# Rescheduling the near form of the gin1 pass: count-piece loads and products, one-hot production ahead of its step, spread-out unit adds, and a two-turn loop body on three engines

A Trainium2 kernel in raw Bass, reviewed for correctness before it was run.

## The reference

~~~python
import numpy as np
import jax
import jax.numpy as jnp
def _softmax(x, axis=-1):
    return jax.nn.softmax(x, axis=axis)
def _gelu(x):
    return jax.nn.gelu(x, approximate=True)
def _silu(x):
    return jax.nn.silu(x)
def _sigmoid(x):
    return jax.nn.sigmoid(x)
def _layernorm(x, axis=-1, eps=1e-05):
    m = jnp.mean(x, axis=axis, keepdims=True)
    v = jnp.var(x, axis=axis, keepdims=True)
    return (x - m) / jnp.sqrt(v + eps)
def _scatter_add(tgt, idx, src, axis=0):
    return tgt.at[idx].add(src)
def _segment_sum(src, seg, n):
    return jax.ops.segment_sum(src, seg, n)
kernel_name = 'mk_gnn_resnorm_d4_gnn_r8_8b0f88'
def setup_inputs(seed: int=0):
    np.random.seed(seed)
    _w = jnp.asarray
    def _rec_inputs():
        import jax
        import jax.numpy as jnp
        _gk = jax.random.key(seed)
        x = -0.0005121 + 1.001 * jax.random.normal(jax.random.fold_in(_gk, 1), (12500, 32), jnp.float32)
        _s = jax.random.randint(jax.random.fold_in(_gk, 2), (100000,), 0, 12500, jnp.int32)
        _d = jax.random.randint(jax.random.fold_in(_gk, 3), (100000,), 0, 12500, jnp.int32)
        _loop = jnp.arange(12500, dtype=jnp.int32)
        src = jnp.concatenate([_s, _d, _loop])
        dst = jnp.concatenate([_d, _s, _loop])
        _o = jnp.argsort(dst, stable=True)
        src = src[_o]
        dst = dst[_o]
        edge_attr_3 = jax.random.uniform(jax.random.fold_in(_gk, 11), (212500, 3), jnp.float32, 0.0, 1)
        return (x, src, dst, edge_attr_3)
    x, src, dst, edge_attr_3 = _rec_inputs()
    def _L0_gnn_setup():
        import jax, jax.numpy as jnp
        import numpy as np
        N = 12500
        E = 200000
        IN_C, HID_C, OUT_C = (32, 64, 32)
        def _gin_conv(x, src, dst, W_a, b_a, W_b, b_b):
            agg = jax.ops.segment_sum(x[src], dst, num_segments=N)
            h = agg + x
            h = jax.nn.relu(h @ W_a + b_a)
            return h @ W_b + b_b
        key = jax.random.key(seed)
        ks = jax.random.split(key, 10)
        x = jax.random.normal(ks[0], (N, IN_C), dtype=jnp.float32)
        edge_index = jax.random.randint(ks[1], (2, E), 0, N, dtype=jnp.int64)
        def lin(k, fan_in, fan_out):
            kw, kb = jax.random.split(k)
            bound = 1.0 / np.sqrt(fan_in)
            W = jax.random.uniform(kw, (fan_in, fan_out), minval=-bound, maxval=bound, dtype=jnp.float32)
            b = jax.random.uniform(kb, (fan_out,), minval=-bound, maxval=bound, dtype=jnp.float32)
            return (W, b)
        W1, b1 = lin(ks[2], IN_C, HID_C)
        W2, b2 = lin(ks[3], HID_C, HID_C)
        W3, b3 = lin(ks[4], HID_C, HID_C)
        W4, b4 = lin(ks[5], HID_C, OUT_C)
        return {'x': x, 'edge_index': edge_index, 'W1': W1, 'b1': b1, 'W2': W2, 'b2': b2, 'W3': W3, 'b3': b3, 'W4': W4, 'b4': b4}
    _L0_gnn_all = _L0_gnn_setup()
    _L0_gnn_in = {k: v for k, v in _L0_gnn_all.items() if k in ('W1', 'b1', 'W2', 'b2', 'W3', 'b3', 'W4', 'b4')}
    del _L0_gnn_all
    def _L1_gnn_setup():
        import jax, jax.numpy as jnp
        import numpy as np
        K = 2
        N_NODES = 12500
        N_EDGES = 200000
        D_FEAT = 32
        key = jax.random.key(seed)
        k1, k2 = jax.random.split(key)
        x = jax.random.normal(k1, (N_NODES, D_FEAT), dtype=jnp.float32)
        edge_index = jax.random.randint(k2, (2, N_EDGES), 0, N_NODES, dtype=jnp.int32)
        return {'x': x, 'edge_index': edge_index}
    _L1_gnn_all = _L1_gnn_setup()
    _L1_gnn_in = {k: v for k, v in _L1_gnn_all.items() if k in ()}
    del _L1_gnn_all
    def _L2_gnn_setup():
        import jax, jax.numpy as jnp
        import numpy as np
        N = 6250
        E = 200000
        C = 32
        KS = 4
        DIM = 3
        K3 = KS ** DIM
        NEG = 0.01
        EPS = 1e-05
        _BITS = np.array([[s >> d & 1 for d in range(DIM)] for s in range(2 ** DIM)], dtype=np.int32)
        def _basis(edge_attr):
            v = edge_attr * (KS - 1)
            lo = jnp.floor(v)
            f = v - lo
            lo = lo.astype(jnp.int32)
            bits = jnp.asarray(_BITS)
            idx = jnp.clip(lo[:, None, :] + bits[None], 0, KS - 1)
            w = jnp.where(bits[None] == 1, f[:, None, :], 1.0 - f[:, None, :])
            basis = jnp.prod(w, axis=-1)
            wi = idx[..., 0] + KS * idx[..., 1] + KS * KS * idx[..., 2]
            return (basis, wi)
        def _sconv(x, src, dst, basis, wi, W, R, b):
            n = x.shape[0]
            z = jnp.einsum('nc,kco->nko', x, W)
            msg = jnp.zeros((src.shape[0], W.shape[2]), x.dtype)
            for s in range(basis.shape[1]):
                msg = msg + basis[:, s, None] * z[src, wi[:, s]]
            agg = jax.ops.segment_sum(msg, dst, num_segments=n)
            cnt = jax.ops.segment_sum(jnp.ones((dst.shape[0],), x.dtype), dst, num_segments=n)
            agg = agg / jnp.clip(cnt, 1.0)[:, None]
            return agg + x @ R + b
        def _bn(x, g, be):
            mu = x.mean(0)
            var = x.var(0)
            return (x - mu) * jax.lax.rsqrt(var + EPS) * g + be
        def _leaky(x):
            return jnp.where(x >= 0, x, NEG * x)
        key = jax.random.key(seed)
        ks = jax.random.split(key, 32)
        inp = {'patch_embs': jax.random.normal(ks[0], (N, C), jnp.float32), 'edge_index': jax.random.randint(ks[1], (2, E), 0, N, jnp.int32), 'edge_attr': jax.random.uniform(ks[2], (E, DIM), jnp.float32)}
        i = 3
        for l in (1, 2, 3):
            inp[f'W{l}'] = jax.random.normal(ks[i], (K3, C, C), jnp.float32) * 0.05
            i += 1
            inp[f'R{l}'] = jax.random.normal(ks[i], (C, C), jnp.float32) * 0.1
            i += 1
            inp[f'b{l}'] = jnp.zeros((C,), jnp.float32)
            inp[f'g{l}'] = jnp.ones((C,), jnp.float32)
            inp[f'be{l}'] = jnp.zeros((C,), jnp.float32)
        return inp
    _L2_gnn_all = _L2_gnn_setup()
    _L2_gnn_in = {k: v for k, v in _L2_gnn_all.items() if k in ('W1', 'R1', 'b1', 'g1', 'be1', 'W2', 'R2', 'b2', 'g2', 'be2', 'W3', 'R3', 'b3', 'g3', 'be3')}
    del _L2_gnn_all
    def _L3_gnn_setup():
        import jax, jax.numpy as jnp
        import numpy as np
        N_NODES = 6250
        DEG = 16
        N_HEAD = 4
        F_IN = 32
        F_OUT = 32
        key = jax.random.key(seed)
        k_h, k_w, k_fw, k_fb = jax.random.split(key, 4)
        h = jax.random.normal(k_h, (N_NODES, F_IN), dtype=jnp.float32)
        src = jnp.repeat(jnp.arange(N_NODES, dtype=jnp.int64), DEG)
        offs = (jnp.arange(DEG, dtype=jnp.int64) + 1) * 97
        dst = (src.reshape(N_NODES, DEG) + offs[None, :]).reshape(-1) % N_NODES
        edge_index = jnp.stack([src, dst], axis=0)
        gain = 1.414
        bound_w = gain * np.sqrt(6.0 / (F_IN + F_OUT))
        w = jax.random.uniform(k_w, (N_HEAD, F_IN, F_OUT), jnp.float32, -bound_w, bound_w)
        bound_fc = np.sqrt(1.0 / (2 * F_OUT))
        fc_w = jax.random.uniform(k_fw, (1, 2 * F_OUT), jnp.float32, -bound_fc, bound_fc)
        fc_b = jax.random.uniform(k_fb, (1,), jnp.float32, -bound_fc, bound_fc)
        bias = jnp.zeros((F_OUT,), jnp.float32)
        return {'h': h, 'edge_index': edge_index, 'w': w, 'fc_w': fc_w, 'fc_b': fc_b, 'bias': bias}
    _L3_gnn_all = _L3_gnn_setup()
    _L3_gnn_in = {k: v for k, v in _L3_gnn_all.items() if k in ('w', 'fc_w', 'fc_b', 'bias')}
    del _L3_gnn_all
    return {'x': x, 'src': src, 'dst': dst, 'edge_attr_3': edge_attr_3, 'L0_gnn_W1': _L0_gnn_in['W1'], 'L0_gnn_b1': _L0_gnn_in['b1'], 'L0_gnn_W2': _L0_gnn_in['W2'], 'L0_gnn_b2': _L0_gnn_in['b2'], 'L0_gnn_W3': _L0_gnn_in['W3'], 'L0_gnn_b3': _L0_gnn_in['b3'], 'L0_gnn_W4': _L0_gnn_in['W4'], 'L0_gnn_b4': _L0_gnn_in['b4'], 'L2_gnn_W1': _L2_gnn_in['W1'], 'L2_gnn_R1': _L2_gnn_in['R1'], 'L2_gnn_b1': _L2_gnn_in['b1'], 'L2_gnn_g1': _L2_gnn_in['g1'], 'L2_gnn_be1': _L2_gnn_in['be1'], 'L2_gnn_W2': _L2_gnn_in['W2'], 'L2_gnn_R2': _L2_gnn_in['R2'], 'L2_gnn_b2': _L2_gnn_in['b2'], 'L2_gnn_g2': _L2_gnn_in['g2'], 'L2_gnn_be2': _L2_gnn_in['be2'], 'L2_gnn_W3': _L2_gnn_in['W3'], 'L2_gnn_R3': _L2_gnn_in['R3'], 'L2_gnn_b3': _L2_gnn_in['b3'], 'L2_gnn_g3': _L2_gnn_in['g3'], 'L2_gnn_be3': _L2_gnn_in['be3'], 'L3_gnn_w': _L3_gnn_in['w'], 'L3_gnn_fc_w': _L3_gnn_in['fc_w'], 'L3_gnn_fc_b': _L3_gnn_in['fc_b'], 'L3_gnn_bias': _L3_gnn_in['bias']}
def reference(x, src, dst, edge_attr_3, L0_gnn_W1, L0_gnn_b1, L0_gnn_W2, L0_gnn_b2, L0_gnn_W3, L0_gnn_b3, L0_gnn_W4, L0_gnn_b4, L2_gnn_W1, L2_gnn_R1, L2_gnn_b1, L2_gnn_g1, L2_gnn_be1, L2_gnn_W2, L2_gnn_R2, L2_gnn_b2, L2_gnn_g2, L2_gnn_be2, L2_gnn_W3, L2_gnn_R3, L2_gnn_b3, L2_gnn_g3, L2_gnn_be3, L3_gnn_w, L3_gnn_fc_w, L3_gnn_fc_b, L3_gnn_bias):
    import jax
    import jax.numpy as jnp
    def _L0_gnn_ref(x, edge_index, W1, b1, W2, b2, W3, b3, W4, b4):
        import jax, jax.numpy as jnp
        import numpy as np
        N = 12500
        E = 200000
        IN_C, HID_C, OUT_C = (32, 64, 32)
        def _gin_conv(x, src, dst, W_a, b_a, W_b, b_b):
            agg = jax.ops.segment_sum(x[src], dst, num_segments=N)
            h = agg + x
            h = jax.nn.relu(h @ W_a + b_a)
            return h @ W_b + b_b
        src, dst = (edge_index[0], edge_index[1])
        h = jax.nn.relu(_gin_conv(x, src, dst, W1, b1, W2, b2))
        out = _gin_conv(h, src, dst, W3, b3, W4, b4)
        return out
    def _L1_gnn_ref(x, edge_index):
        import jax, jax.numpy as jnp
        import numpy as np
        K = 2
        N_NODES = 12500
        N_EDGES = 200000
        D_FEAT = 32
        n = x.shape[0]
        x = jax.nn.relu(x)
        loops = jnp.arange(n, dtype=edge_index.dtype)
        src = jnp.concatenate([edge_index[0], loops])
        dst = jnp.concatenate([edge_index[1], loops])
        deg = jax.ops.segment_sum(jnp.ones_like(src, dtype=x.dtype), dst, num_segments=n)
        dinv = jax.lax.rsqrt(jnp.maximum(deg, 1.0))
        norm = (dinv[src] * dinv[dst])[:, None]
        for _ in range(K):
            x = jax.ops.segment_sum(x[src] * norm, dst, num_segments=n)
        return x
    def _L2_gnn_ref(patch_embs, edge_index, edge_attr, W1, R1, b1, g1, be1, W2, R2, b2, g2, be2, W3, R3, b3, g3, be3):
        import jax, jax.numpy as jnp
        import numpy as np
        N = 6250
        E = 200000
        C = 32
        KS = 4
        DIM = 3
        K3 = KS ** DIM
        NEG = 0.01
        EPS = 1e-05
        _BITS = np.array([[s >> d & 1 for d in range(DIM)] for s in range(2 ** DIM)], dtype=np.int32)
        def _basis(edge_attr):
            v = edge_attr * (KS - 1)
            lo = jnp.floor(v)
            f = v - lo
            lo = lo.astype(jnp.int32)
            bits = jnp.asarray(_BITS)
            idx = jnp.clip(lo[:, None, :] + bits[None], 0, KS - 1)
            w = jnp.where(bits[None] == 1, f[:, None, :], 1.0 - f[:, None, :])
            basis = jnp.prod(w, axis=-1)
            wi = idx[..., 0] + KS * idx[..., 1] + KS * KS * idx[..., 2]
            return (basis, wi)
        def _sconv(x, src, dst, basis, wi, W, R, b):
            n = x.shape[0]
            z = jnp.einsum('nc,kco->nko', x, W)
            msg = jnp.zeros((src.shape[0], W.shape[2]), x.dtype)
            for s in range(basis.shape[1]):
                msg = msg + basis[:, s, None] * z[src, wi[:, s]]
            agg = jax.ops.segment_sum(msg, dst, num_segments=n)
            cnt = jax.ops.segment_sum(jnp.ones((dst.shape[0],), x.dtype), dst, num_segments=n)
            agg = agg / jnp.clip(cnt, 1.0)[:, None]
            return agg + x @ R + b
        def _bn(x, g, be):
            mu = x.mean(0)
            var = x.var(0)
            return (x - mu) * jax.lax.rsqrt(var + EPS) * g + be
        def _leaky(x):
            return jnp.where(x >= 0, x, NEG * x)
        src, dst = (edge_index[0], edge_index[1])
        basis, wi = _basis(edge_attr)
        x = _bn(_leaky(_sconv(patch_embs, src, dst, basis, wi, W1, R1, b1)) + patch_embs, g1, be1)
        x = _bn(_leaky(_sconv(x, src, dst, basis, wi, W2, R2, b2)) + x, g2, be2)
        x = _bn(_sconv(x, src, dst, basis, wi, W3, R3, b3) + x, g3, be3)
        return x
    def _L3_gnn_ref(h, edge_index, w, fc_w, fc_b, bias):
        import jax, jax.numpy as jnp
        import numpy as np
        N_NODES = 6250
        DEG = 16
        N_HEAD = 4
        F_IN = 32
        F_OUT = 32
        n_head, f_in, f_out = w.shape
        n = h.shape[0]
        src, dst = (edge_index[0], edge_index[1])
        hp = jnp.einsum('nf,hfo->hno', h, w)
        w_src = fc_w[0, :f_out]
        w_dst = fc_w[0, f_out:]
        a_src = jnp.einsum('hnf,f->hn', hp, w_src)
        a_dst = jnp.einsum('hnf,f->hn', hp, w_dst)
        e = a_src[:, src] + a_dst[:, dst] + fc_b[0]
        e = jax.nn.leaky_relu(e, negative_slope=0.2)
        seg_max = jax.ops.segment_max(e.T, src, num_segments=n)
        e = jnp.exp(e - seg_max.T[:, src])
        seg_sum = jax.ops.segment_sum(e.T, src, num_segments=n)
        att = e / seg_sum.T[:, src]
        msg = att[:, :, None] * hp[:, dst, :]
        agg = jax.vmap(lambda m: jax.ops.segment_sum(m, src, num_segments=n))(msg)
        out = agg.mean(axis=0) + bias
        return out
    edge_index = jnp.stack([src, dst])
    x = _layernorm(x + _L0_gnn_ref(x, edge_index, L0_gnn_W1, L0_gnn_b1, L0_gnn_W2, L0_gnn_b2, L0_gnn_W3, L0_gnn_b3, L0_gnn_W4, L0_gnn_b4), axis=-1)
    x = _layernorm(x + _L1_gnn_ref(x, edge_index), axis=-1)
    x = _layernorm(x + _L2_gnn_ref(x, edge_index, edge_attr_3, L2_gnn_W1, L2_gnn_R1, L2_gnn_b1, L2_gnn_g1, L2_gnn_be1, L2_gnn_W2, L2_gnn_R2, L2_gnn_b2, L2_gnn_g2, L2_gnn_be2, L2_gnn_W3, L2_gnn_R3, L2_gnn_b3, L2_gnn_g3, L2_gnn_be3), axis=-1)
    x = _layernorm(x + _L3_gnn_ref(x, edge_index, L3_gnn_w, L3_gnn_fc_w, L3_gnn_fc_b, L3_gnn_bias), axis=-1)
    return x
_drawn_inputs = setup_inputs
def setup_inputs(seed=0):
    import zlib
    import numpy as np
    out = dict(_drawn_inputs(seed))
    spreads = {'L2_gnn_b1': (0.0, 0.1),
     'L2_gnn_g1': (1.0, 0.2),
     'L2_gnn_be1': (0.0, 0.79),
     'L2_gnn_b2': (0.0, 0.299),
     'L2_gnn_g2': (1.0, 0.2),
     'L2_gnn_be2': (0.0, 0.8),
     'L2_gnn_b3': (0.0, 0.8),
     'L2_gnn_g3': (1.0, 0.2),
     'L2_gnn_be3': (0.0, 0.1),
     'L3_gnn_bias': (0.0, 0.1)}
    factors = {'L0_gnn_b3': 4.44, 'L2_gnn_W2': 3.702, 'L2_gnn_W3': 2.914}
    for name, (base, spread) in spreads.items():
        noise = np.random.default_rng([zlib.crc32(name.encode()), seed]).standard_normal(out[name].shape)
        drawn = base * np.exp(spread * noise) if base else spread * noise
        out[name] = jnp.asarray(drawn.astype(out[name].dtype))
    for name, factor in factors.items():
        out[name] = (out[name] * factor).astype(out[name].dtype)
    return out
~~~

## The kernel before

This version passed the check below.

Parts that the change does not touch are left out, as marked.

~~~python
from contextlib import ExitStack
import concourse.bass as bass
from concourse import mybir
F32 = mybir.dt.float32
BF16 = mybir.dt.bfloat16
F16 = mybir.dt.float16
I32 = mybir.dt.int32
ALU = mybir.AluOpType
ACT = mybir.ActivationFunctionType
AX = mybir.AxisListType
P = 128
N = 12500
C = 32
HID = 64
NT = -(-N // P)
NP = NT * P
LAST_ROWS = N - (NT - 1) * P
E = 212500
G = 16
TW = 12
GW = 144
SUB = 4
SUBS = G // SUB
AHEAD = 8
ET = 1664
RING = 4
TURNS = ET // (RING * G)
HALVES = RING * TURNS
WIN = P
BT = 7
BN = BT * P
QT = P // C
QUADS = (0, BT - QT)
BLOCKS = NT // BT
RCH = ET // P
LINEAR = ["gin1", "gin2", "gcn1", "gcn2"]
LW = 12
DT = 832
DENSE = {"gin1": 416, "gin2": 640, "gcn1": DT, "gcn2": DT}
UNIT = {"gin1": 32, "gin2": 40, "gcn1": 32, "gcn2": 32}
NEAR_TURNS = {"gin1": 13, "gin2": 8, "gcn1": 13, "gcn2": 13}
UPT = 2
PIECES = {"gin1": 2, "gin2": 2, "gcn1": 3, "gcn2": 3}
STEPS = 8
SPLIT1 = 3 * C + 1
OCT = 8
HIS = 11
NCH = 9
CODES = NCH * HIS * LW
GROUP = NCH * HIS * LW * OCT
KS = 4
K12 = KS * KS
BASIS = KS + K12
STARTS = (0, 352, 704, 1056, 1408)
SIZES = (384, 384, 384, 384, 256)
MOST = max(SIZES)
SEAM = 8
HEADS = 4
SCAL = 2 * HEADS
L3ROW = C + SCAL
BIG = 1.0e30
TABLE_PARTS = ((0, 25), (25, 50), (50, 75), (75, NT))
PARTS = len(TABLE_PARTS)
EPS = 1e-5
# ... lines 65 to 71 left out
class Signal:
    WAY = ["close"]
# ... lines 74 to 89 left out
def build(nc, x, src_tile, dst_tile, dst_base, half_base, src_row, dst_ext, attr_tile, gW1, gb1, gW2, gb2, gW3, gb3,
          gW4, gb4, sW, sR, sb_, sg, sbe, aw, fc_w, fc_b, abias, out):
    ctx = ExitStack()
    with ctx:
        def sb(name, shape, dt=F32):
            return ctx.enter_context(nc.sbuf_tensor(name, shape, dt))
        def sem(name):
            return ctx.enter_context(nc.semaphore(name))
        tab_h = nc.dram_tensor("tab_h", [NP, HID], F32).ap()
        tabs = {n: nc.dram_tensor(f"tab_{n}", [NP, C], F32).ap() for n in ("gcn1", "gcn2", "sp1", "sp2", "sp3")}
        tab_att = nc.dram_tensor("tab_att", [NP, L3ROW], F32).ap()
        basis_d = nc.dram_tensor("basis_d", [P, ET * BASIS], F32).ap()
        cnt_d = nc.dram_tensor("cnt_d", [NP], F32).ap()
        counts_d = nc.dram_tensor("counts_d", [DT // OCT, NCH, P, GROUP // NCH], BF16).ap()
        edge_rows = nc.dram_tensor("edge_rows", [P, ET * L3ROW], F32).ap()
        TABLE = {"gin1": x, "gin2": tab_h, "gcn1": tabs["gcn1"], "gcn2": tabs["gcn2"], "sp1": tabs["sp1"],
                 "sp2": tabs["sp2"], "sp3": tabs["sp3"], "collect": tab_att}
        ROW = {p: C for p in TABLE}
        ROW["gin2"], ROW["collect"] = HID, L3ROW
        PASSES = ["gin1", "gin2", "gcn1", "gcn2", "sp1", "sp2", "sp3", "collect", "apply"]
        SPLINE = ["sp1", "sp2", "sp3"]
# ... lines 111 to 263 left out
        ps = ctx.enter_context(nc.psum_tensor("ps", [P, 8, 512], F32))
# ... lines 265 to 269 left out
        AGGREGATES = [p for p in PASSES if p != "collect"]
# ... lines 271 to 314 left out
        basis_in = [sem("basis_in0"), sem("basis_in1")]
        gathered = {p: [sem(f"got_{p}{r}") for r in range(RING)] for p in TABLE if p not in SPLINE}
        quarter_in = [[sem(f"quarter_in{r}{s}") for s in range(SUBS)] for r in range(RING)]
        rows_in = [sem("rows_in0"), sem("rows_in1")]
# ... lines 319 to 337 left out
        NODE = ["gin1", "gin2", "gcn1", "gcn2", "sp1", "sp2", "sp3", "apply"]
        HIDDEN = ["gin1", "gin2"]
# ... lines 340 to 345 left out
        TURNED = ["x", "gin2", "gcn1", "sp1", "sp2", "sp3", "collect"]
        PROJ = ["sp1", "sp2", "sp3", "collect"]
# ... lines 348 to 359 left out
        LEADS = {"pe": [sums_ready, ut_ps, z_ready, mom_ps, agg_ps, out_ps, turned_ps, proj_ps, cturn_ps],
# ... lines 361 to 367 left out
        def two_ways(eng, rest, counters=()):
            eng.wait_ge(far_known, 1)
            is_far = eng.value_load(far_i[0:1, 0:1], min_val=0, max_val=1)
            before = [c[0] for c in counters]
            with eng.If(is_far == 0):
                Signal.WAY[0] = "close"
                rest(True)
            for c, n in zip(counters, before):
                c[0] = n
            with eng.Else():
                Signal.WAY[0] = "wide"
                rest(False)
            Signal.WAY[0] = "close"
        def ring_uses(p, close, r):
            n = 0
            for q in PASSES[:PASSES.index(p)]:
                ring = ring_of(q, close)
                n += (near_halves(q) if close else halves) // ring if r < ring else 0
            return n
        def piece_uses(p, r):
            return sum(c % PIECES[p] == r for c in range(NCH)) * units[p] if p == "gin1" else (
                units[p] * NCH // PIECES[p] if r < PIECES[p] else 0)
        def pieces_before(p):
            return [sum(piece_uses(q, r) for q in list(UNIT)[:list(UNIT).index(p)]) for r in range(3)]
        def gin1_subs(o):
            return [divmod(m, SUBS) for m in range(3 * o, 3 * o + 3)]
        def gin1_chunk(o, x, first):
            c = 3 * (o - (STEPS - 3)) + x if first else 2 * o + x if x < 2 else NCH
            return c if 0 <= c < NCH else None
        def gin1_loads(o, b, first):
            place = {(o, 3): [2 * o + 2], (o, 6): [2 * o + 3]}
            if first:
                place = {(4, 3): [0, 1], (5, 3): [2], (5, 6): [3], (6, 0): [4], (6, 3): [5], (6, 6): [6], (7, 0): [7],
                         (7, 3): [8]}
            return [c for c in place.get((o, b), []) if c < NCH]
        def moment_place(t):
            at_ = 256 * (t % 2)
            return ps[:, (t // 2) % SUB, at_:at_ + K12 * TW]
        def sums_bank(p, s):
            return 6 if p == "gin1" else 6 + s % 2
        def oh_near(p):
            return oh_near1 if p == "gin1" else oh_near2
        def near_plan(p):
            hpt = near_halves(p) // NEAR_TURNS[p]
            steps, left = [], [(j, s) for j in range(hpt) for s in range(SUBS)]
            for c in range(UPT * NCH):
                upto = (c + 1) * hpt * SUBS // (UPT * NCH)
                steps.append((divmod(c, NCH), [left.pop(0) for _ in range(upto - (hpt * SUBS - len(left)))]))
            return hpt, steps
        def hold(eng, name, s, value):
            eng.wait_ge(s, value)
            if name == "pool":
                eng.sem_inc(asked_pool, 1)
        def quarter_landed(eng, name, p, r, s, uses):
            hold(eng, name, quarter_in[r][s], uses * (16 * SUB) + 16 * SUB * TURNS * SPLINE.index(p))
# ... lines 423 to 428 left out
        def rows(p, r):
            w = {"gin1": C + 4, "apply": L3ROW}.get(p) or ROW[p]
            return work[:, r * G * w:(r + 1) * G * w].rearrange("p (t c) -> p t c", c=w)
        def one_hot_rows(p):
            return oh if p in SPLINE or p == "apply" else oh_rows
        def acc_rows(p):
            return {"gin1": C + 1, "gin2": HID, "apply": P}.get(p, C)
        def flat(bank, n, rows_=P):
            return ps[0:rows_, bank:bank + -(-n // 512), :].rearrange("p b n -> p (b n)")[:, 0:n]
        STORES = ["gin2", "gcn1", "gcn2", "sp1", "sp2", "sp3", "collect"]
        LOADS = [
# ... lines 440 to 459 left out
        def _(sp):
# ... lines 461 to 464 left out
            def store_table(p):
                n = STORES.index(p)
                src = {"gin2": tb_h, "gcn1": tb, "gcn2": tb, "collect": tb_att}.get(p, xc[:, :, :])
                for q, (t0, t1) in enumerate(TABLE_PARTS):
                    sp.wait_ge(table_ready, PARTS * n + q + 1)
                    sp.dma_start(TABLE[p].rearrange("(t p) c -> p t c", p=P)[:, t0:t1, :],
                                 src[:, t0:t1, :]).then_inc(stored, 16)
            def index_loads(p, close=True):
                near, ring = close and p in UNIT, ring_of(p, close)
                turns, hpt = (NEAR_TURNS[p], near_halves(p) // NEAR_TURNS[p]) if near else (TURNS, RING)
                first = DENSE[p] if near else 0
                if near and p == "gin1":
                    def load_idx(i, j):
                        r, use = j % ring, (hpt // ring) * i + j // ring
                        if not (isinstance(use, int) and use == 0):
                            sp.wait_ge(gathered[p][r], use * (16 * G))
                        sp.dma_start(idx[:, r, :],
                                     src_tile[:, bass.ds((hpt * i + j) * G + first, G)]).then_inc(idx_in[r], 16)
                    for j in range(ring):
                        load_idx(0, j)
# ... lines 485 to 641 left out
        def _(pe):
# ... lines 643 to 656 left out
            def turns_of_rows(p, k, s):
# ... lines 658 to 662 left out
                last.then_inc(ut_ps.sem, 1)
            def kernels_product(p, k, s, half):
                u = 2 * (SUBS * k + s) + half
                hold(pe, "pe", ut_ready.sem, ut_ready.done(p, SUBS * k + s))
# ... lines 667 to 675 left out
            def edge_pass(p):
                with pe.Fori(0, TURNS) as i:
                    for r in range(RING):
                        k, h = RING * i + r, r % 2
                        hold(pe, "pe", onehot_ready.sem, onehot_ready.done(p, k))
                        if p in SPLINE:
# ... lines 682 to 690 left out
                            message_sums(p, k, h, SUBS - 1)
                        elif p == "apply":
                            for s in range(SUBS):
                                hold(pe, "pe", u_ready.sem, u_ready.done(p, SUBS * k + s))
# ... lines 695 to 718 left out
            def piece_product(p, c, r, landed, sides):
                groups = UNIT[p] // OCT
                hold(pe, "pe", piece_in[r], landed * 16)
                for hi in range(HIS):
                    t = c * HIS + hi
                    if t >= NT:
                        continue
                    got = piece(p, r)[:, :, hi * OCT * LW:(hi + 1) * OCT * LW]
                    for part, m, bank, at_ in sides:
                        to = ps[0:m, bank, at_:at_ + UNIT[p] * LW].rearrange("p (g n) -> p g n", g=groups)
                        last = nc.tensor.matmul(to, part[:, t, 0:m], got, start=(t == 0), stop=(t == NT - 1))
                last.then_inc(piece_used.sem, 1)
            def near_gin1(p):
                hpt = near_halves(p) // NEAR_TURNS[p]
                def dense(unit, c):
                    if c == 0:
                        hold(pe, "pe", unit_added.sem, unit_added.done(p, adds[p] * unit - 1))
                    uses = (NCH + 1) // 2 if c % 2 == 0 else NCH // 2
                    piece_product(p, c, c % 2, unit * uses + (c // 2 + 1), [(parts1, SPLIT1, 7, 0)])
                def turn_(i, first=False):
                    for o in range(STEPS):
                        for x, (j, s) in enumerate(gin1_subs(o)):
                            k, h, r = hpt * i + j, j % 2, j % 3
                            if s == 0:
                                hold(pe, "pe", onehot_ready.sem, onehot_ready.done(p, k))
                                hold(pe, "pe", gathered[p][r], ((hpt // 3) * i + (j // 3 + 1)) * (16 * G))
                            near_sums(p, k, h, s, lambda q: rows(p, r)[:, s * SUB + q, 0:acc_rows(p)])
                            for b in range(3 * x, min(3 * x + 3, OCT)):
                                build_counts(OCT * (STEPS * i + o) + b, b)
                            c = gin1_chunk(o, x, first)
                            if c is not None:
                                dense(i, c)
                pe.wait_ge(parts_ready, 1)
                turn_(0, first=True)
                with pe.Fori(1, NEAR_TURNS[p]) as i:
                    turn_(i)
            def near_pass(p):
                hpt, steps = near_plan(p)
                npr, n_in = PIECES[p], pieces_before(p)
                pe.wait_ge(parts_ready, list(UNIT).index(p) + 1)
                with pe.Fori(0, NEAR_TURNS[p]) as i:
                    for c, ((u, ch), subs_) in enumerate(steps):
                        unit, r = UPT * i + u, c % npr
                        if ch == 0:
                            hold(pe, "pe", unit_added.sem, unit_added.done(p, adds[p] * (unit - 1) - 1))
                        sides = [(high_mid, P, 2 * u, 0), (low, HID, 2 * u + 1, 0)] if p == "gin2" else [(parts3g, 3 * C, u, 0)]
                        piece_product(p, ch, r, (UPT * NCH // npr) * i + (c // npr + 1 + n_in[r]), sides)
                        for j, s in subs_:
                            k, h, rr = hpt * i + j, j % 2, j % RING
                            if s == 0:
                                hold(pe, "pe", onehot_ready.sem, onehot_ready.done(p, k))
                                hold(pe, "pe", gathered[p][rr], ((hpt // RING) * i + (j // RING + 1)) * (16 * G))
                            near_sums(p, k, h, s, lambda q: rows(p, rr)[:, s * SUB + q, 0:acc_rows(p)])
            def moments(p):
                l = SPLINE.index(p)
                def times_kernels(k, h, part):
                    if part == 0:
                        hold(pe, "pe", mom_added.sem, mom_added.done(p, G * k - 1))
                        hold(pe, "pe", mom_zero.sem, mom_zero.done(p, k))
                        hold(pe, "pe", agg_added.sem, agg_added.done(p, k - 2))
# ... lines 779 to 781 left out
                    if part == K12 // SUBS - 1:
                        last.then_inc(agg_ps.sem, 1)
                with pe.Fori(0, HALVES // 2) as i:
                    for h in range(2):
                        k = 2 * i + h
                        for t in range(G):
# ... lines 788 to 796 left out
                            if t % 2 == 1:
                                last.then_inc(mom_ps.sem, 2)
                            if t >= AHEAD and t % 2 == 1:
                                times_kernels(k, h, (t - AHEAD) // 2)
                for part in range(SUBS):
                    times_kernels(HALVES, 0, part)
            def half_sums(p, q):
                first, n, before = chunk_halves(q)
                with pe.Fori(0, n // 2) as i:
                    for h in range(2):
                        k = 2 * i + (h + before)
# ... lines 808 to 966 left out
        def _(act):
# ... lines 968 to 978 left out
            def turn(name):
                with act.Fori(0, BLOCKS // 2) as i:
                    for h in range(2):
                        b = 2 * i + h
# ... lines 983 to 1007 left out
            def store_basis():
                with act.Fori(0, HALVES // 2) as i:
                    for h in range(2):
                        k = 2 * i + h
# ... lines 1012 to 1014 left out
            def store_counts():
                def load_piece(unit, c):
                    before = NCH * unit + (c - (2 if c >= 2 else 2 * c + 1))
                    hold(act, "act", piece_used.sem, piece_used.done("gin1", before))
                    if c == 0:
# ... lines 1020 to 1023 left out
                def load_attributes(k, h):
                    act.dma_start(attr[:, h, :, :].rearrange("p t d -> p (t d)"),
                                  attr_tile[:, bass.ds(k * (G * 3), G * 3)]).then_inc(attr_in[h], 16)
                def turn_(i, first=False, last=False):
                    for o in range(STEPS):
                        k, h = STEPS * i + o, o % 2
                        out_ = staged_counts[:, h, :].rearrange("p (q m t w) -> p q m t w", q=3, t=OCT, w=LW)
                        for b in range(OCT):
                            hold(act, "act", built.sem, built.done("gin1", OCT * k + b))
                            if b == 0:
                                hold(act, "act", counts_out[h], 16 * (STEPS // 2) * i + 16 * (o // 2 + 1))
                            nc.scalar.activation(out_[:, :, :, b, :],
                                                 ps[:, 3 * (b % 2):3 * (b % 2) + 3, 0:CODES // 3]
                                                 .rearrange("p q (m w) -> p q m w", w=LW), ACT.Copy).then_inc(evicted.sem, 1)
                            if b == 4:
                                act.wait_ge(bas_ready.sem, bas_ready.done("gin1", k))
                                act.dma_start(basis_d[:, bass.ds(k * (G * BASIS), G * BASIS)],
                                              bas[:, h, :, :].rearrange("p t k -> p (t k)")).then_inc(bas_out[h], 16)
                                if not (last and o >= STEPS - 2):
                                    load_attributes(k + 2, h)
                            for c in gin1_loads(o, b, first):
                                load_piece(i, c)
                        act.wait_ge(evicted.sem, evicted.done("gin1", OCT * k + OCT - 1))
                        act.dma_start(counts_d[bass.ds(k, 1), :, :, :].rearrange("g c p n -> p (g c) n"),
                                      staged_counts[:, h, :].rearrange("p (c n) -> p c n", c=NCH)).then_inc(counts_out[h], 16)
                    if not last:
                        for c in range(2):
                            load_piece(i + 1, c)
                for h in range(2):
                    load_attributes(h, h)
                turn_(0, first=True)
                with act.Fori(1, NEAR_TURNS["gin1"] - 1) as i:
                    turn_(i)
                turn_(NEAR_TURNS["gin1"] - 1, last=True)
            def load_counts(p):
                groups, npr = UNIT[p] // OCT, PIECES[p]
                with act.Fori(0, NEAR_TURNS[p]) as i:
                    for c in range(UPT * NCH):
                        u, ch = divmod(c, NCH)
                        hold(act, "act", piece_used.sem, piece_used.done(p, UPT * NCH * i + (c - npr)))
                        act.dma_start(piece(p, c % npr),
                                      counts_d[bass.ds((UPT * i + u) * groups, groups), ch, :, :]
                                      .rearrange("g p n -> p g n")).then_inc(piece_in[c % npr], 16)
            def copy_turned_rows(p):
                with act.Fori(0, HALVES // 2) as i:
                    for h in range(2):
                        for s in range(SUBS):
                            g = SUBS * (2 * i + h) + s
                            hold(act, "act", ut_ps.sem, ut_ps.done(p, g))
                            act.wait_ge(z_ready.sem, z_ready.done(p, 2 * (g - 2) + 1))
                            nc.scalar.activation(ut[:, s % 2, :, :].rearrange("p t n -> p (t n)"), ps[:, s % 2, :],
                                                 ACT.Copy).then_inc(ut_ready.sem, 1)
            def clear_moments(p):
                def clear(h):
                    return nc.scalar.activation(mom[:, h, :, :], zero[:, :].unsqueeze(2).broadcast_to([P, K12, GW + TW]), ACT.Copy)
                clear(1).then_inc(mom_zero.sem, 1)
                clear(0).then_inc(mom_zero.sem, 1)
                with act.Fori(0, HALVES // 2) as i:
                    for h in range(2):
                        k = 2 * i + h
                        hold(act, "act", agg_ps.sem, agg_ps.done(p, k))
                        clear(1 - h).then_inc(mom_zero.sem, 1)
            def collect():
                with act.Fori(0, TURNS) as i:
                    for r in range(RING):
                        k = RING * i + r
# ... lines 1090 to 1095 left out
            def collect_in_chunks():
# ... lines 1097 to 1122 left out
                for k in range(HALVES):
                    keep(k)
                    for job, q in late.get(k, []):
                        job(q)
            def chunk_turns(name, n):
                with act.Fori(0, n // 2) as i:
                    for h in range(2):
                        c = 2 * i + h
# ... lines 1131 to 1146 left out
            def rest(close):
# ... lines 1148 to 1153 left out
                if close:
                    for h in range(2):
                        act.wait_ge(counts_out[h], 16 * (1 + DT // OCT // 2))
                    load_counts("gin2")
                hidden("gin2")
# ... lines 1159 to 1183 left out
        def _(dve):
# ... lines 1185 to 1192 left out
            class TurnLink:
                def __init__(self, i, n):
                    self.i, self.n, self.k = i, n, 0
                def __call__(self, ins):
# ... lines 1197 to 1199 left out
                    dve.wait_ge(turn_chain, self.i * self.n + (turn_base[0] + self.k))
                def close(self, turns):
                    assert self.k == self.n
                    turn_base[0] += self.n * turns
# ... lines 1204 to 1279 left out
            def node_phase(p, close):
# ... lines 1281 to 1314 left out
                dve.wait_ge(out_done.sem, out_done.done(p, BLOCKS - 1))
            def make_basis(tl, i, h):
                hold(dve, "dve", attr_in[h], (i + 1) * 16)
                hold(dve, "dve", bas_out[h], i * 16)
# ... lines 1319 to 1336 left out
            def one_hots_ahead(p, k, h, s):
# ... lines 1338 to 1342 left out
                if s == SUBS - 1:
                    ins.then_inc(onehot_ready.sem, 1)
            def add_windows(p, k, s, firsts):
                m, g = acc_rows(p), SUBS * k + s
                hold(dve, "dve", sums_ready.sem, sums_ready.done(p, g))
                for q in range(SUB):
                    window = acc[0:m, bass.ds(firsts[s * SUB + q], WIN)]
                    dve.wait_ge(added.sem, added.done(p, SUB * g + q - 1))
                    v.tensor_tensor(window, window, ps[0:m, 6 + s % 2, q * WIN:(q + 1) * WIN], ALU.add)\
                     .then_inc(added.sem, 1)
            def weight_rows(p, k, h, r, s, close=False, uses=None):
                g, t0 = SUBS * k + s, s * SUB
                if close:
# ... lines 1356 to 1365 left out
                v.tensor_tensor(u0[:, s % 2, :, :].rearrange("p t (a c) -> p t a c", c=C),
                                rows(p, r)[:, t0:t0 + SUB, 0:C].unsqueeze(2).broadcast_to([P, SUB, 4, C]),
                                wts.unsqueeze(3).broadcast_to([P, SUB, 4, C]), ALU.mult).then_inc(u_ready.sem, 1)
            def messages(p, k, h, s, half, tl):
                u, t0 = 2 * (SUBS * k + s) + half, s * SUB + 2 * half
                z = ps[:, 2 + 2 * half:4 + 2 * half, :].rearrange("p t (k c) -> p t k c", c=C)
                dve.wait_ge(z_ready.sem, z_ready.done(p, u))
                v.tensor_tensor(zb[:, half, :, :, :], z,
                                bs[:, h, t0:t0 + 2, KS:].unsqueeze(3).broadcast_to([P, 2, K12, C]),
                                ALU.mult).then_inc(y_ready.sem, 1)
                dve.wait_ge(y_ready.sem, y_ready.done(p, u))
                v.tensor_reduce(msg[:, s % 2, 2 * half:2 * half + 2, :],
                                zb[:, half, :, :, :].rearrange("p t k c -> p t c k"),
                                axis=AX.X, op=ALU.add).then_inc(msg_ready.sem, 1)
            def edge_pass(p):
                if p in LINEAR:
                    for s in range(SUBS):
                        one_hots_ahead(p, 0, 0, s)
                with dve.Fori(0, TURNS) as i:
                    tl = TurnLink(i, 4 * RING) if p == "gin1" else None
                    for r in range(RING):
                        k, h = RING * i + r, r % 2
                        dve.load(regs, base[0:1, bass.ds(k * G, G)])
                        firsts = [dve.snap(r, min_val=0, max_val=N) for r in regs]
                        if p in SPLINE:
                            half_landed(dve, "dve", p, r, i + 1)
# ... lines 1392 to 1395 left out
                            for s in range(SUBS):
                                messages(p, k, h, s, 0, tl)
                                messages(p, k, h, s, 1, tl)
                                if s + 2 < SUBS:
                                    weight_rows(p, k, h, r, s + 2)
                                if s >= 1:
                                    add_windows(p, k, s - 1, firsts)
                            add_windows(p, k, SUBS - 1, firsts)
                        elif p == "apply":
                            one_hots(p, k, h)
                            hold(dve, "dve", rows_in[h], (2 * i + (r // 2 + 1)) * 16)
                            weight_rows(p, k, h, h, 0)
                            weight_rows(p, k, h, h, 1)
                            for s in range(SUBS):
                                add_windows(p, k, s, firsts)
                                if s + 2 < SUBS:
                                    weight_rows(p, k, h, h, s + 2)
                        else:
                            if p == "gin1":
                                make_basis(tl, 2 * i + r // 2, h)
                            for s in range(SUBS):
                                add_windows(p, k, s, firsts)
                                one_hots_ahead(p, k + 1, 1 - h, s)
                if p == "gin1":
                    tl.close(TURNS)
            def near_one_hots(p, k, h):
                hold(dve, "dve", sums_ready.sem, sums_ready.done(p, SUBS * (k - 2) + SUBS - 1))
                v.tensor_tensor(oh_near(p)[:, h, :, :], iota_f[:, 0:LW].unsqueeze(1).broadcast_to([P, G, LW]),
                                loc[:, bass.ds(k * G + DENSE[p], G)].unsqueeze(2).broadcast_to([P, G, LW]),
                                ALU.is_equal).then_inc(onehot_ready.sem, 1)
            def firsts_from(tile0, n):
                dve.load(regs[0:n], base[0:1, bass.ds(tile0, n)])
                return [dve.snap(reg, min_val=0, max_val=N) for reg in regs[0:n]]
            def add_near(p, k, s, firsts):
                m, g = acc_rows(p), SUBS * k + s
                hold(dve, "dve", sums_ready.sem, sums_ready.done(p, g))
                for q in range(SUB):
                    window = acc[0:m, bass.ds(firsts[q], LW)]
                    dve.wait_ge(added.sem, added.done(p, SUB * g + q - 1))
                    v.tensor_tensor(window, window, ps[0:m, sums_bank(p, s), q * LW:(q + 1) * LW], ALU.add)\
                     .then_inc(added.sem, 1)
            def code_one_hots(n, b):
                if b % SUB == 0:
                    hold(dve, "dve", built.sem, built.done("gin1", n - SUB - 1))
                    for q in range(SUB):
                        ins = v.tensor_scalar(lo_oh[:, (b // SUB) % 2, q, :], code_iota[:, 0:P],
                                              src_lo[:, bass.ds(n + q, 1)], None, ALU.is_equal)
                    ins.then_inc(lo_made.sem, 1)
                hold(dve, "dve", built.sem, built.done("gin1", n - 4))
                v.tensor_scalar(code_oh[:, b % 4, :], code_iota, code[:, bass.ds(n, 1)], None,
                                ALU.is_equal).then_inc(code_made.sem, 1)
            def near_gin1(p):
                hpt = near_halves(p) // NEAR_TURNS[p]
                tl_base = turn_base[0]
                def add_octs(unit, octs, n_added):
                    dve.wait_ge(added.sem, added.done(p, n_added - 1))
                    add_unit(p, unit, [(SPLIT1, 7, 0)], octs)
                    dve.wait_ge(unit_added.sem, unit_added.done(p, adds[p] * unit + OCT * (octs[-1] + 1) - 1))
                def turn_(i, tl, first=False):
                    for o in range(STEPS):
                        n = OCT * (STEPS * i + o)
                        for b in range(4):
                            code_one_hots(n + b, b)
                        make_basis(tl, (STEPS // 2) * i + o // 2, o % 2)
                        firsts = firsts_from(SUBS * SUB * hpt * i + (3 * SUB * o + DENSE[p]), 3 * SUB)
                        for x, (j, s) in enumerate(gin1_subs(o)):
                            k = hpt * i + j
                            add_near(p, k, s, firsts[SUB * x:SUB * (x + 1)])
                            if s == 0:
                                near_one_hots(p, k + 1, (j + 1) % 2)
                            if x < 2:
                                code_one_hots(n + 4 + 2 * x, 4 + 2 * x)
                                code_one_hots(n + 5 + 2 * x, 5 + 2 * x)
                        octs = {STEPS - 3: [0], STEPS - 2: [1], STEPS - 1: [2, 3]}.get(o, []) if not first else []
                        if octs:
                            add_octs(i, octs, SUB * (SUBS * hpt * i + 3 * (o + 1)))
                    if first:
                        add_octs(0, list(range(UNIT[p] // OCT)), SUB * SUBS * hpt)
                near_one_hots(p, 0, 0)
                tl = TurnLink(0, 4 * STEPS)
                turn_(0, tl, first=True)
                tl.close(1)
                with dve.Fori(1, NEAR_TURNS[p]) as i:
                    tl = TurnLink(i - 1, 4 * STEPS)
                    turn_(i, tl)
                tl.close(NEAR_TURNS[p] - 1)
            def add_unit(p, unit, sides, octs=None):
                octs = range(UNIT[p] // OCT) if octs is None else octs
                hold(dve, "dve", piece_used.sem, piece_used.done(p, NCH * unit + (NCH - 1)))
                for t0 in (oct_ * OCT for oct_ in octs):
                    firsts = firsts_from(unit * UNIT[p] + t0, OCT)
                    for t in range(OCT):
                        for e, (m, bank, from_) in enumerate(sides):
                            n = adds[p] * unit + (t0 + t) * len(sides) + e
                            at_ = from_ + (t0 + t) * LW
                            window = acc[0:m, bass.ds(firsts[t], LW)]
                            dve.wait_ge(unit_added.sem, unit_added.done(p, n - 1))
                            v.tensor_tensor(window, window, ps[0:m, bank, at_:at_ + LW], ALU.add)\
                             .then_inc(unit_added.sem, 1)
            def near_pass(p):
                hpt, steps = near_plan(p)
                turns = NEAR_TURNS[p]
                def add_octs(unit, u, octs, n_added):
                    dve.wait_ge(added.sem, added.done(p, n_added - 1))
                    add_unit(p, unit, [(P, 2 * u, 0), (HID, 2 * u + 1, 0)] if p == "gin2" else [(3 * C, u, 0)], octs)
                    dve.wait_ge(unit_added.sem, unit_added.done(
                        p, adds[p] * unit + adds[p] // UNIT[p] * OCT * (octs[-1] + 1) - 1))
                def turn_(i, first=False):
                    n_added = 0
                    for (u, ch), subs_ in steps:
                        if 1 <= ch <= UNIT[p] // OCT and not (first and u == 0):
                            add_octs(UPT * i + (u - 1), (u - 1) % UPT, [ch - 1], SUB * (SUBS * hpt * i + n_added))
                        for j, s in subs_:
                            k = hpt * i + j
                            add_near(p, k, s, firsts_from(k * G + (s * SUB + DENSE[p]), SUB))
                            if s == 0:
                                near_one_hots(p, k + 1, (j + 1) % 2)
                            n_added += 1
                dve.wait_ge(acc_clear, BLOCKS * list(UNIT).index(p))
                near_one_hots(p, 0, 0)
                turn_(0, first=True)
                with dve.Fori(1, turns) as i:
                    turn_(i)
                add_octs(UPT * turns - 1, UPT - 1, list(range(UNIT[p] // OCT)), added.events(p))
            def split_rows(p):
                if p == "gin1":
                    high, mid, lo = (parts1[:, :, q:q + C] for q in (0, C + 1, 2 * C + 1))
                    left, src = x_left, xn[:, :, :]
                    link(v.memset(parts1[:, :, C:C + 1], 1.0))
                elif p == "gin2":
                    dve.wait_ge(stored, 16 * PARTS)
                    high, mid, lo, left, src = (high_mid[:, :, 0:HID], high_mid[:, :, HID:], low, tb_h, tb_h)
# ... lines 1528 to 1535 left out
            def moments(p):
# ... lines 1537 to 1560 left out
                def add_aggregate(k, h):
# ... lines 1562 to 1565 left out
                    v.tensor_tensor(to, to, ps[0:C, 4 + h, 0:GW], ALU.add).then_inc(agg_added.sem, 1)
                def turn_(i, last):
                    for r in range(RING):
                        k, h, after = RING * i + r, r % 2, (r + 1) % RING
# ... lines 1570 to 1779 left out
            def rest(close):
# ... lines 1781 to 1786 left out
                if close:
# ... lines 1788 to 1797 left out
                    for h in range(2):
                        dve.wait_ge(counts_out[h], 16 * (1 + DT // OCT // 2))
                else:
                    edge_pass("gin1")
# ... lines 1802 to 1881 left out
def kernel(x, src, dst, edge_attr_3, L0_gnn_W1, L0_gnn_b1, L0_gnn_W2, L0_gnn_b2, L0_gnn_W3, L0_gnn_b3, L0_gnn_W4,
# ... lines 1883 to 1912 left out
    ap = {k[3:]: nc.dram_tensor(k, a.shape, mybir.dt.from_np(a.dtype), kind="ExternalInput").ap() for k, a in arrays.items()}
    out = nc.dram_tensor("out", (N, C), F32, kind="ExternalOutput").ap()
# ... lines 1915 to 1921 left out
~~~

## The change

The gin1 near pass builds count tiles, sums near edges and multiplies dense count pieces in one interleaved schedule. The change makes the vector engine produce the first four code one-hots of a step at the end of the previous step, and carries the last oct of each unit's adds into the next turn. To leave room for those adds, the tensor engine starts a unit's products later: one in step 0, then two per step, with the piece loads moved to match. The turn loops on the tensor, scalar and vector engines now hold two turns per trip.

~~~diff
--- before.py
+++ after.py
@@ -391,12 +391,17 @@
             return [sum(piece_uses(q, r) for q in list(UNIT)[:list(UNIT).index(p)]) for r in range(3)]
         def gin1_subs(o):
             return [divmod(m, SUBS) for m in range(3 * o, 3 * o + 3)]
         def gin1_chunk(o, x, first):
-            c = 3 * (o - (STEPS - 3)) + x if first else 2 * o + x if x < 2 else NCH
+            if first:
+                c = 3 * (o - (STEPS - 3)) + x
+            elif o == 0:
+                c = 0 if x == 1 else NCH
+            else:
+                c = 2 * o - 1 + x if x < 2 else NCH
             return c if 0 <= c < NCH else None
         def gin1_loads(o, b, first):
-            place = {(o, 3): [2 * o + 2], (o, 6): [2 * o + 3]}
+            place = {(0, 6): [2], (o, 3): [2 * o + 1], (o, 6): [2 * o + 2]}
             if first:
                 place = {(4, 3): [0, 1], (5, 3): [2], (5, 6): [3], (6, 0): [4], (6, 3): [5], (6, 6): [6], (7, 0): [7],
                          (7, 3): [8]}
             return [c for c in place.get((o, b), []) if c < NCH]
@@ -749,10 +754,11 @@
                             if c is not None:
                                 dense(i, c)
                 pe.wait_ge(parts_ready, 1)
                 turn_(0, first=True)
-                with pe.Fori(1, NEAR_TURNS[p]) as i:
-                    turn_(i)
+                with pe.Fori(0, NEAR_TURNS[p] // 2) as i:
+                    turn_(2 * i + 1)
+                    turn_(2 * i + 2)
             def near_pass(p):
                 hpt, steps = near_plan(p)
                 npr, n_in = PIECES[p], pieces_before(p)
                 pe.wait_ge(parts_ready, list(UNIT).index(p) + 1)
@@ -1051,10 +1057,12 @@
                             load_piece(i + 1, c)
                 for h in range(2):
                     load_attributes(h, h)
                 turn_(0, first=True)
-                with act.Fori(1, NEAR_TURNS["gin1"] - 1) as i:
-                    turn_(i)
+                with act.Fori(0, NEAR_TURNS["gin1"] // 2 - 1) as i:
+                    turn_(2 * i + 1)
+                    turn_(2 * i + 2)
+                turn_(NEAR_TURNS["gin1"] - 2)
                 turn_(NEAR_TURNS["gin1"] - 1, last=True)
             def load_counts(p):
                 groups, npr = UNIT[p] // OCT, PIECES[p]
                 with act.Fori(0, NEAR_TURNS[p]) as i:
@@ -1450,36 +1458,48 @@
                 def add_octs(unit, octs, n_added):
                     dve.wait_ge(added.sem, added.done(p, n_added - 1))
                     add_unit(p, unit, [(SPLIT1, 7, 0)], octs)
                     dve.wait_ge(unit_added.sem, unit_added.done(p, adds[p] * unit + OCT * (octs[-1] + 1) - 1))
-                def turn_(i, tl, first=False):
+                def turn_(i, tl, first=False, last=False):
                     for o in range(STEPS):
-                        n = OCT * (STEPS * i + o)
-                        for b in range(4):
-                            code_one_hots(n + b, b)
+                        n, n_added = OCT * (STEPS * i + o), SUB * SUBS * hpt * i + 3 * SUB * o
+                        if o == 0 and not first:
+                            add_octs(i - 1, [OCTS - 1], n_added)
+                        firsts = firsts_from(n_added + DENSE[p], 3 * SUB)
                         make_basis(tl, (STEPS // 2) * i + o // 2, o % 2)
-                        firsts = firsts_from(SUBS * SUB * hpt * i + (3 * SUB * o + DENSE[p]), 3 * SUB)
                         for x, (j, s) in enumerate(gin1_subs(o)):
                             k = hpt * i + j
                             add_near(p, k, s, firsts[SUB * x:SUB * (x + 1)])
                             if s == 0:
                                 near_one_hots(p, k + 1, (j + 1) % 2)
                             if x < 2:
                                 code_one_hots(n + 4 + 2 * x, 4 + 2 * x)
                                 code_one_hots(n + 5 + 2 * x, 5 + 2 * x)
-                        octs = {STEPS - 3: [0], STEPS - 2: [1], STEPS - 1: [2, 3]}.get(o, []) if not first else []
-                        if octs:
-                            add_octs(i, octs, SUB * (SUBS * hpt * i + 3 * (o + 1)))
+                        if not (last and o == STEPS - 1):
+                            for b in range(4):
+                                code_one_hots(n + OCT + b, b)
+                        if not first and o >= STEPS - OCTS + 1:
+                            add_octs(i, [o - (STEPS - OCTS + 1)], n_added + 3 * SUB)
                     if first:
-                        add_octs(0, list(range(UNIT[p] // OCT)), SUB * SUBS * hpt)
+                        add_octs(0, list(range(OCTS - 1)), SUB * SUBS * hpt)
+                    if last:
+                        add_octs(i, [OCTS - 1], SUB * SUBS * hpt * (i + 1))
+                OCTS, turns = UNIT[p] // OCT, NEAR_TURNS[p]
                 near_one_hots(p, 0, 0)
+                for b in range(4):
+                    code_one_hots(b, b)
                 tl = TurnLink(0, 4 * STEPS)
                 turn_(0, tl, first=True)
                 tl.close(1)
-                with dve.Fori(1, NEAR_TURNS[p]) as i:
-                    tl = TurnLink(i - 1, 4 * STEPS)
-                    turn_(i, tl)
-                tl.close(NEAR_TURNS[p] - 1)
+                with dve.Fori(0, turns // 2 - 1) as i:
+                    for half in range(2):
+                        tl = TurnLink(2 * i + half, 4 * STEPS)
+                        turn_(2 * i + (1 + half), tl)
+                tl.close(turns - 3)
+                for i in (turns - 2, turns - 1):
+                    tl = TurnLink(0, 4 * STEPS)
+                    turn_(i, tl, last=i == turns - 1)
+                    tl.close(1)
             def add_unit(p, unit, sides, octs=None):
                 octs = range(UNIT[p] // OCT) if octs is None else octs
                 hold(dve, "dve", piece_used.sem, piece_used.done(p, NCH * unit + (NCH - 1)))
                 for t0 in (oct_ * OCT for oct_ in octs):
~~~

## The check

The check is the build for the chip, then a run in the instruction-level simulator with its race detector on. The run must end, and the outputs must be finite and agree with the reference within bounds. The ways it can end:

A. it passes
B. a data race: two accesses to the same memory (SBUF, PSUM or DRAM) that nothing orders, a PSUM bank conflict among them
C. a semaphore race: a wait that different increments can meet, or an increment or clear that is not ordered with a wait and can change what the wait sees
D. deadlock or hang: instructions wait on each other for ever, whether the build finds the cycle, the simulator stops, or the run times out
E. NaN or inf turns up in an output or on the way
F. wrong values: finite, but they differ from the reference by more than the check allows
G. a read of memory that was never written or still holds another tile's data, or an access out of bounds
H. the build refuses the kernel: no space, an operand or instruction that the hardware rules do not allow, or a check of the builder such as low-precision accumulation
I. the chip stops the program with an error

## The review, before the run

**Trip counts.** gin1 has 78 near halves, 13 turns, `hpt` = 6, and 13 dense units of 32 tiles.
- PE runs turn 0, then `2 * i + 1` and `2 * i + 2` for i in 0..5, which is turns 1 to 12.
- ACT runs 0, then 1 to 10, then 11 and 12. DVE does the same.
- `TurnLink` closes with 1, 10, 1 and 1 turns of 32 links. All of this is safe.

**Code one-hots.** The prologue makes 0..3. Each step makes n+4..n+7, then n+8..n+11, and the very last step skips the second group.
- That gives 832 in order, matching 104 octs of builds.
- The guards `built.done("gin1", n - SUB - 1)` and `n - 4` still protect the two `lo_oh` slots and the four `code_oh` slots.
- The late group waits only for builds 3..7 of the current step, whose codes are already made. There is no cycle.

**Unit adds and bank 7.** Turn 0 adds octs 0..2. Later turns add oct 3 of the previous unit at `o == 0`, then octs 0..2 at steps 5, 6 and 7. The last turn adds its own oct 3.
- Each call waits on `added` with the right count (96·i + 12·o, or 12 more) and then on `unit_added`.
- `dense(i, 0)` still waits for all adds of unit i−1, so the start of accumulation in bank 7 is ordered. DVE does that work before the adds PE needs next, so there is no deadlock.

**Products.** For later turns `gin1_chunk` gives chunk 0 at (0,1), 1 and 2 in step 1, 3 and 4 in step 2, 5 and 6 in step 3, and 7 and 8 in step 4. Each appears once, and chunk 8 precedes the step-5 adds.

**Piece loads: the least trusted place.** The end of each ACT turn is unchanged: `for c in range(2):` / `load_piece(i + 1, c)`. Chunks 0 and 1 of the next unit are therefore already requested. The new table is `{(0, 6): [2], (o, 3): [2 * o + 1], (o, 6): [2 * o + 2]}`.
- At o = 0 the second entry is (0,3): [1], so chunk 1 is loaded again. The separate `(0, 6)` entry does not remove it.
- Loads per later turn come to 1, 2, ..., 8, on top of the preloaded 0 and 1.

The guard does not stop the second load. For c = 1 it waits for `piece_used` at `NCH * unit - 2`, which is chunk 7 of the previous unit and already met. Nothing visible makes ACT wait for the first load's `piece_in[1]`. PE does not wait on that semaphore until `dense(1, 1)` at step 1, while the second load goes out after eviction 3 of step 0. Two DMAs then write piece slot 1 with no order between them. The Trainium skill's page "DMA: Bandwidth & Descriptors" says that sharing a queue does not order two DMAs.

The counting breaks as well. `dense` expects four odd loads per unit.
- In turn 1, chunk 1 waits for `piece_in[1]` ≥ 16·5 = 80, which the first copy meets, so the second may still be writing while PE reads.
- Chunk 3 waits for 96, which the duplicate can supply before the real chunk 3 lands.
- The surplus grows by one load per turn to 12. gin2's `pieces_before` still assumes 52 odd loads, so its odd-slot waits are early too.

**What surfaces first.** The unordered write into slot 1 happens when the duplicate runs, before PE reaches the ambiguous wait. A data race is the likeliest report. If the detector treats same-queue DMAs as ordered, or checks waits first, it would be a semaphore race. Surplus increments only release waits early, so a hang is unlikely. Shapes and dtypes are unchanged, and the wrong piece would give finite wrong values.

Chances: A 5%, B 54%, C 32%, D 3%, E 0%, F 3%, G 1%, H 2%, I 0%.

Forecast: B

## The result

The version failed with a data race.

~~~text
RaceCondition: Single-core race (core 0)
WRITE(work) without proper synchronization with prior op WRITE(work) that updates piece_in1 to 80, but this WRITE only waited on piece_in1 >= 64. Both are SDMA packets (numbered per (queue, engine) ring, over the whole run, in the order their producers registered them): prior is packets on HWDGE queue of Activation (qActDynamicHW) engines 0,1,2,3,4,5,6,7,8,9,10,11,12,13,14,15 (#92 on engine 0); current is packets on HWDGE queue of Activation (qActDynamicHW) engines 0,1,2,3,4,5,6,7,8,9,10,11,12,13,14,15 (#93 on engine 0): same ring (engine 0), but no packet from #92 up to (not including) #93 ca [cut]
Prior Instruction I-18620 : ACT DMACopy wait:S[piece_used]>=11 out=[dt.bfloat16@work_set+18052:[[22288, 128], [1056, 4], [1, 1056]]] in=[dt.bfloat16@counts_d_set+5001216:[[1056, 128], [1216512, 4], [1, 1056]]] queue=qActDynamicHW mode=Copy oob_is_err=True cce_op=AluOpType.bypass single_packet=False ant_dge_precooked=True  update:S[piece_in1]+=16
Current Instruction I-18668 : ACT DMACopy out=[dt.bfloat16@work_set+18052:[[22288, 128], [1056, 4], [1, 1056]], R64[Activation_bcreg0_lo:Activation_bcreg0_hi]] in=[dt.bfloat16@counts_d_set:R[Activation_tmp_18666][[1056, 128], [1216512, 4], [1, 1056]], R64[Activation_bcreg0_lo:Activation_bcreg0_hi]] queue=qActDynamicHW mode=Copy oob_is_err=True cce_op=AluOpType.bypass single_packet=False ant_dge_precooked=True  update:S[piece_in1]+=16
~~~

## The repair

A later version passed the same check. Against the failing version:

~~~diff
--- before.py
+++ after.py
@@ -394,19 +394,19 @@
         def gin1_chunk(o, x, first):
             if first:
                 c = 3 * (o - (STEPS - 3)) + x
             elif o == 0:
                 c = 0 if x == 1 else NCH
             else:
                 c = 2 * o - 1 + x if x < 2 else NCH
             return c if 0 <= c < NCH else None
         def gin1_loads(o, b, first):
-            place = {(0, 6): [2], (o, 3): [2 * o + 1], (o, 6): [2 * o + 2]}
+            place = {(max(o, 1), 3): [2 * o + 1], (o, 6): [2 * o + 2]}
             if first:
                 place = {(4, 3): [0, 1], (5, 3): [2], (5, 6): [3], (6, 0): [4], (6, 3): [5], (6, 6): [6], (7, 0): [7],
                          (7, 3): [8]}
             return [c for c in place.get((o, b), []) if c < NCH]
         def moment_place(t):
             at_ = 256 * (t % 2)
             return ps[:, (t // 2) % SUB, at_:at_ + K12 * TW]
         def sums_bank(p, s):
             return 6 if p == "gin1" else 6 + s % 2
~~~

## Why

**The fault.** `load_piece(1, 1)` is issued twice. The end of each ACT turn except the last still runs `for c in range(2):` / `load_piece(i + 1, c)`, so chunks 0 and 1 of the next unit are on their way before that turn begins. The changed table for later turns is `place = {(0, 6): [2], (o, 3): [2 * o + 1], (o, 6): [2 * o + 2]}`. At `o = 0` its `(o, 3)` entry is `(0, 3): [1]`, so chunk 1 is loaded again after eviction 3 of step 0.

**How the message follows.**
- In turn 0 the odd chunks 1, 3, 5 and 7 go to piece slot 1. That is four loads, or `piece_in1` = 64.
- The preload of unit 1, chunk 1 at the end of turn 0 raises it to 80. This is the "prior op WRITE(work) that updates piece_in1 to 80".
- The source address confirms it. One group is 9·128·1056 = 1216512 elements, a unit is 4 groups (4866048), and one chunk is 128·1056 = 135168. Their sum is 5001216, the offset printed for I-18620, which is unit 1, chunk 1.
- The next DMA that ACT issues in code order is the one at `o = 0`, `b = 3` of turn 1. The basis store comes only at `b == 4`. This fits ring numbers #92 and #93, and I-18668 has the same destination, `work_set+18052`, with a source taken from a register.
- Its guard for `c = 1` is `before` = 9·1 + (1 − 3) = 7, the product of chunk 7 of unit 0. PE had waited for `piece_in[1]` at 16·(3 + 1) = 64 before that product. So ACT knows only of 64, and nothing orders the second write after the first.

PE does not hold the reader's side of this. `dense(1, 1)` sits in step 1, and ACT waits for no result of it before the second load.

**The repair.** The only line changed is the table: `place = {(max(o, 1), 3): [2 * o + 1], (o, 6): [2 * o + 2]}`. At `o = 0` the key becomes `(1, 3)`, which a lookup with `o = 0` never asks for. For `o >= 1` the entries are as before. Dropping `(0, 6): [2]` changes nothing, because `(o, 6)` at `o = 0` already gives `[2]`.

Each later unit is then loaded as 0 and 1 in advance, 2 at (0,6), 3 and 4 in step 1, 5 and 6 in step 2, and 7 and 8 in step 3. That is five even and four odd loads, which is what `uses` in `dense` and `piece_uses` count.

This is a cure. The extra DMA is gone, and with it the surplus of 16 on `piece_in[1]` in each of turns 1 to 12. The new product placement, the early one-hots, the carried last oct and the two-turn loops are all kept by the version that passed, so they did not cause the failure.

**Not settled.** The printed `piece_used` ≥ 11 depends on an offset in lines left out. It fits an index of 7 plus one plus a lead of 3, but the address is the firmer proof. No run shows what the surplus increments would have done later, since the run stopped at the first race.

## On a chip

Harm is possible but was not run. The Trainium skill's page "DMA: Bandwidth & Descriptors" says that two DMAs on one queue are not ordered in their writes, and that increments from two DMAs in flight on one semaphore can meet a wait early. By the code both copies carry the same chunk, so the overlap of the two writes alone would leave the right bytes. The harm would come in other ways: increments of the second copy can fill in for engines of the first that have not landed when PE waits for chunk 1, the extra 16 can meet PE's wait for chunk 3, or the late copy can land over chunk 3. In each case the sums can be wrong.

## The review in hindsight

The review forecast the letter that came and named the two writes. The step that decided it was evaluating the table at its first index beside the unchanged code: "At o = 0 the second entry is (0,3): [1], so chunk 1 is loaded again." It then tested whether the guard could save the case, and found that `piece_used` at `NCH * unit - 2` is an event of the previous unit that is already met. That is the same knowledge the tool prints as "only waited on piece_in1 >= 64".

Its numbers hold. The first copy does bring `piece_in1` to 80. The surplus of one load per turn, 12 in all, follows from the code, though the run stopped before it could matter.

It gave 32% to a semaphore race in case the detector ordered DMAs of one queue or checked waits first. The message shows that a shared ring did not order these two: both writes are on the same ring and are still reported. There is no real flaw in the argument.

## What to carry to other kernels

When a load schedule is shifted by formula, write out the full list of chunks for the first step, the steady steps and the last step, together with any preload that stays outside the formula. Each chunk should appear exactly once, and the loads per slot should equal the count that the consumer's waits assume. A guard on the reader of the slot's older contents does not order two later loads into that slot. Sharing one DMA queue does not order them either.
